# A change to a kernel

A Trainium2 kernel in Tile. Each change is traced through the code before it is run; then its result is given, and at the end why.

## The inputs

The reference program's inputs, by name, type and shape:

~~~text
x: float32 [64, 64, 256]
cond_512: float32 [64, 128]
itok_BxS_0_999: int32 [64, 64]
itok_BxS_0_4: int32 [64, 64]
cond_64: float32 [64, 64]
fside_Bx32_0: float32 [64, 32]
mask_BxS_ik0: int32 [64, 64]
L0_cond_down_project: float32 [256, 64]
L0_cond_down_gamma: float32 [128, 64]
L0_cond_down_beta: float32 [128, 64]
L0_cond_up_project: float32 [64, 256]
L0_cond_up_gamma: float32 [128, 256]
L0_cond_up_beta: float32 [128, 256]
L1_cond_W_dec: float32 [128, 7710]
L1_cond_b_dec: float32 [7710]
L1_cond_V: float32 [30, 256]
L2_cond_k_aff_w: float32 [256, 128]
L2_cond_k_aff_b: float32 [256]
L2_cond_k_w: float32 [256, 256]
L2_cond_k_b: float32 [256]
L2_cond_o_aff_w: float32 [256, 128]
L2_cond_o_aff_b: float32 [256]
L2_cond_o_w: float32 [256, 256]
L2_cond_o_b: float32 [256]
L3_cond_pw_g: float32 [250, 256]
L3_cond_pw_b: float32 [250, 256]
L3_cond_cp_g: float32 [5, 256]
L3_cond_cp_b: float32 [5, 256]
L3_cond_tm_g: float32 [5, 256]
L3_cond_tm_b: float32 [5, 256]
L3_cond_ms_g: float32 [3, 256]
L3_cond_ms_b: float32 [3, 256]
L3_cond_mem_W1: float32 [128, 256]
L3_cond_mem_b1: float32 [256]
L3_cond_mem_W2: float32 [256, 256]
L3_cond_mem_b2: float32 [256]
L3_cond_mem_g: float32 [256]
L3_cond_mem_be: float32 [256]
L3_cond_noi_W1: float32 [64, 256]
L3_cond_noi_b1: float32 [256]
L3_cond_noi_W2: float32 [256, 256]
L3_cond_noi_b2: float32 [256]
L3_cond_noi_g: float32 [256]
L3_cond_noi_be: float32 [256]
L3_cond_res_W1: float32 [32, 256]
L3_cond_res_b1: float32 [256]
L3_cond_res_W2: float32 [256, 256]
L3_cond_res_b2: float32 [256]
L3_cond_res_g: float32 [256]
L3_cond_res_be: float32 [256]
L3_cond_int_W1: float32 [1536, 256]
L3_cond_int_b1: float32 [256]
L3_cond_int_W2: float32 [256, 256]
L3_cond_int_b2: float32 [256]
L3_cond_int_g: float32 [256]
L3_cond_int_be: float32 [256]
L3_cond_aw: float32 [6]
~~~

## The kernel

This version passes the check below.

~~~python
from contextlib import ExitStack
import concourse.bass as bass
import concourse.tile as tile
from concourse import mybir
from concourse.masks import make_identity
from concourse._compat import with_exitstack
F32 = mybir.dt.float32
I32 = mybir.dt.int32
AF = mybir.ActivationFunctionType
ALU = mybir.AluOpType
AX = mybir.AxisListType
B, S, D, C = 64, 64, 256, 128
T = B * S
HB = 64
K1, K1P = 30, 32
NH, HD = 16, 16
CH = 512
CB = CH // S
NC = T // CH
PT = 256
PB = PT // S
ROLL = 9
EPS2 = 1e-8
EPS3 = 1e-5
COLS = ["k_b", "o_b", "k_aff_b", "o_aff_b", "mem_b1", "noi_b1", "res_b1", "int_b1"]
def view(ap, dims, off=0):
    return bass.AP(ap.tensor, ap.offset + off, [ap.ap[0]] + [list(d) for d in dims])
def rep(ap, n):
    return bass.AP(ap.tensor, ap.offset, [list(d) for d in ap.ap] + [[0, n]])
def over(ap, n):
    return bass.AP(ap.tensor, ap.offset, [list(ap.ap[0]), [0, n]] + [list(d) for d in ap.ap[1:]])
@with_exitstack
def tile_kernel(ctx: ExitStack, tc: tile.TileContext, a: dict, out: bass.AP):
    nc = tc.nc
    mm = nc.tensor.matmul
    const = ctx.enter_context(tc.tile_pool(name="const", bufs=1))
    ps = ctx.enter_context(tc.tile_pool(name="ps", bufs=6, space=bass.MemoryType.PSUM))
    ps_av = ctx.enter_context(tc.tile_pool(name="ps_av", bufs=2, space=bass.MemoryType.PSUM))
    xin = ctx.enter_context(tc.tile_pool(name="xin", bufs=3))
    tabp = ctx.enter_context(tc.tile_pool(name="tab", bufs=2))
    def bank(name):
        return ps.tile([128, 512], F32, tag="bank", name=name)
    def load(pool, name, src, shape, dtype=F32, eng=None):
        t = pool.tile(shape, dtype, tag=name, name=name)
        (eng or nc.sync).dma_start(t, src)
        return t
    ident = const.tile([128, 128], F32, tag="ident", name="ident")
    make_identity(nc, ident)
    neghalf = const.tile([128, 2], F32, tag="neghalf", name="neghalf")
    nc.gpsimd.memset(neghalf, -0.5)
    ones = const.tile([128, HB], F32, tag="ones", name="ones")
    nc.gpsimd.memset(ones, 1.0)
    onesz = const.tile([128, 2, 128], F32, tag="onesz", name="onesz")
    nc.gpsimd.memset(onesz, 0.0)
    nc.gpsimd.memset(onesz[0:HB, 0, :], 1.0)
    nc.gpsimd.memset(onesz[HB:128, 1, :], 1.0)
    upz = const.tile([128, 2, D], F32, tag="upz", name="upz")
    nc.gpsimd.memset(upz, 0.0)
    condT = load(const, "condT", a["condT"], [128, B])
    cols = load(const, "cols", a["cols"], [128, len(COLS), 2])
    dp = load(const, "dp", a["down_project"].rearrange("(k p) h -> p k h", p=128), [128, 2, HB])
    nc.sync.dma_start(upz[0:HB, 0, :], a["up_project"])
    nc.sync.dma_start(upz[HB:128, 1, :], a["up_project"])
    col = {n: cols[:, i, :] for i, n in enumerate(COLS)}
    U = const.tile([128, 2, B, K1P], F32, tag="U", name="U")
    nc.gpsimd.memset(U, 0.0)
    ubias = const.tile([K1P, B], F32, tag="ubias", name="ubias")
    V = const.tile([K1P, D], F32, tag="V", name="V")
    nc.gpsimd.memset(V, 0.0)
    nc.gpsimd.memset(ubias, 0.0)
    G = const.tile([128, NC, 2, PB], F32, tag="G", name="G")
    ugT = const.tile([128, 2, B], F32, tag="ugT", name="ugT")
    ubT = const.tile([128, 2, B], F32, tag="ubT", name="ubT")
    style = {n: const.tile([128, 2, B], F32, tag=f"style_{n}", name=f"style_{n}") for n in "ko"}
    demod = {n: const.tile([128, 2, B], F32, tag=f"demod_{n}", name=f"demod_{n}") for n in "ko"}
    wT = {n: const.tile([128, 2, D], F32, tag=f"w_{n}", name=f"w_{n}") for n in "ko"}
    W1 = {n: const.tile([128, 2, D], F32, tag=f"W1_{n}", name=f"W1_{n}") for n in "htsx"}
    bigtab = const.tile([B + 8, D], F32, tag="bigtab", name="bigtab")
    ids = load(const, "ids", a["ids"], [128, 3, T // 128], I32)
    evals = load(const, "evals", a["evals"], [B + 8, 1])
    xTd = a["xT"].rearrange("(k p) t -> p k t", p=128)
    def load_x(c):
        x = xin.tile([128, 2, CH], F32, tag="x", name=f"x_{c}")
        nc.sync.dma_start(x, xTd[:, :, c * CH : (c + 1) * CH])
        return x
    def gather(P):
        pw = tabp.tile([128, 2, 2 * D], F32, tag="pw", name=f"pw_{P}")
        cg = tabp.tile([128, 2, 2 * D], F32, tag="cg", name=f"cg_{P}")
        mg = tabp.tile([128, 2, D], F32, tag="mg", name=f"mg_{P}")
        for t in range(2):
            for i, (dst, tab) in enumerate(((pw, "pw_tab"), (cg, "cg_tab"), (mg, "ms_tab"))):
                nc.gpsimd.indirect_dma_start(
                    out=dst[:, t, :], out_offset=None, in_=a[tab],
                    in_offset=bass.IndirectOffsetOnAxis(ap=ids[:, i, 2 * P + t : 2 * P + t + 1], axis=0))
        ei = tabp.tile([B + 8, PT], I32, tag="ei", name=f"ei_{P}")
        nc.sync.dma_start(ei[B : B + 5, :], a["comp"][P * PT : (P + 1) * PT].partition_broadcast(5))
        nc.sync.dma_start(ei[B + 5 : B + 8, :], a["mask"][P * PT : (P + 1) * PT].partition_broadcast(3))
        oh = tabp.tile([B + 8, PT], F32, tag="oh", name=f"oh_{P}")
        nc.gpsimd.tensor_copy(oh[0:B, :].rearrange("p (b s) -> p b s", s=S), rep(ident[0:B, P * PB : (P + 1) * PB], S))
        nc.vector.tensor_scalar(oh[B : B + 8, :], ei[B : B + 8, :], evals[B : B + 8, :], None, ALU.is_equal)
        return pw, cg, mg, oh
    with tc.tile_pool(name="setup", bufs=1) as sp, tc.tile_pool(name="stmp", bufs=2) as st:
        down_gamma = load(sp, "down_gamma", a["down_gamma"], [128, HB])
        down_beta = load(sp, "down_beta", a["down_beta"], [128, HB])
        up_gamma = load(sp, "up_gamma", a["up_gamma"], [128, D])
        up_beta = load(sp, "up_beta", a["up_beta"], [128, D])
        W_dec = sp.tile([128, (D + 1) * K1], F32, tag="W_dec", name="W_dec")
        half = 128 * K1
        nc.scalar.dma_start(W_dec[:, 0:half], a["W_dec"][:, 0:half])
        nc.scalar.dma_start(W_dec[:, half:], a["W_dec"][:, half:])
        bdec = load(sp, "bdec", a["b_dec"][0 : D * K1].rearrange("(c p k) -> p c k", p=128, k=K1), [128, 2, K1])
        bdecl = load(sp, "bdecl", a["b_dec"][D * K1 :].rearrange("(k o) -> k o", o=1), [K1, 1])
        nc.sync.dma_start(V[0:K1, :], a["V"])
        xs = {c: load_x(c) for c in range(2)}
        tabs = {0: gather(0)}
        aff = {n: load(sp, f"aff_{n}", a[f"{n}_aff_wT"], [128, D]) for n in "ko"}
        for n in "ko":
            nc.sync.dma_start(wT[n], a[f"{n}_wT"].rearrange("(k p) o -> p k o", p=128))
        condH = condT.rearrange("m (c h b) -> m c h b", h=2, b=PB)
        pg = bank("pg")
        for i, w in enumerate((down_gamma, down_beta)):
            for h in range(2):
                mm(pg[h * HB : (h + 1) * HB, i * 32 : (i + 1) * 32].rearrange("p (c b) -> p c b", b=PB),
                   w, condH[:, :, h, :], start=True, stop=True)
            nc.vector.tensor_copy(G[:, :, i, :], pg[:, i * 32 : (i + 1) * 32].rearrange("p (c b) -> p c b", b=PB))
        for w, dst in ((up_gamma, ugT), (up_beta, ubT)):
            pu = bank("pu")
            for k in range(2):
                mm(pu[:, k * B : (k + 1) * B], w[:, k * 128 : (k + 1) * 128], condT, start=True, stop=True)
            nc.vector.tensor_copy(dst.rearrange("p k b -> p (k b)"), pu[:, 0 : 2 * B])
        Wd = W_dec[:, 0 : D * K1].rearrange("m (c i k) -> m c i k", c=2, k=K1)
        for c in range(2):
            for k0 in range(0, K1, 8):
                n = min(8, K1 - k0)
                pU = bank("pU")
                for k in range(n):
                    mm(pU[:, k * B : (k + 1) * B], Wd[:, c, :, k0 + k], condT, start=True, stop=True)
                nc.vector.tensor_tensor(
                    U[:, c, :, k0 : k0 + n].rearrange("p b k -> p k b"),
                    pU[:, 0 : n * B].rearrange("p (k b) -> p k b", b=B),
                    rep(bdec[:, c, k0 : k0 + n], B), ALU.add)
        pub = bank("pub")
        mm(pub[0:K1, 0:B], W_dec[:, D * K1 :], condT, start=True, stop=True)
        nc.vector.tensor_scalar(ubias[0:K1, :], pub[0:K1, 0:B], bdecl, None, ALU.add)
        for n in "ko":
            pst = bank("pst")
            for k in range(2):
                mm(pst[:, k * B : (k + 1) * B], aff[n][:, k * 128 : (k + 1) * 128], condT, start=True, stop=True)
            nc.vector.tensor_tensor(style[n], pst[:, 0 : 2 * B].rearrange("p (k b) -> p k b", b=B),
                                    rep(col[f"{n}_aff_b"], B), ALU.add)
            sq = st.tile([128, 2, B], F32, tag="sq", name="sq")
            nc.vector.tensor_tensor(sq, style[n], style[n], ALU.mult)
            wsq = st.tile([128, 2, D], F32, tag="wsq", name="wsq")
            nc.vector.tensor_tensor(wsq, wT[n], wT[n], ALU.mult)
            pd = bank("pd")
            for o in range(2):
                for k in range(2):
                    mm(pd[:, o * B : (o + 1) * B], wsq[:, k, o * 128 : (o + 1) * 128], sq[:, k, :],
                       start=(k == 0), stop=(k == 1))
            ve = st.tile([128, 2 * B], F32, tag="ve", name="ve")
            nc.vector.tensor_scalar(ve, pd[:, 0 : 2 * B], EPS2, None, ALU.add)
            r0 = st.tile([128, 2 * B], F32, tag="r0", name="r0")
            nc.scalar.activation(r0, ve, AF.Sqrt)
            nc.vector.reciprocal(r0, r0)
            nc.vector.tensor_tensor(ve, ve, r0, ALU.mult)
            nc.vector.tensor_tensor(ve, ve, r0, ALU.mult)
            nc.vector.tensor_scalar(ve, ve, -0.5, 1.5, ALU.mult, ALU.add)
            nc.vector.tensor_tensor(demod[n].rearrange("p k b -> p (k b)"), ve, r0, ALU.mult)
        aw = load(sp, "aw", a["aw"].partition_broadcast(128), [128, 6])
        amax = sp.tile([128, 1], F32, tag="amax", name="amax")
        nc.vector.tensor_reduce(amax, aw, AX.X, ALU.max)
        nc.vector.tensor_scalar(aw, aw, amax, None, ALU.subtract)
        nc.scalar.activation(aw, aw, AF.Exp)
        asum = sp.tile([128, 1], F32, tag="asum", name="asum")
        nc.vector.tensor_reduce(asum, aw, AX.X, ALU.add)
        nc.vector.reciprocal(asum, asum)
        nc.vector.tensor_scalar(aw, aw, asum, None, ALU.mult)
        W1r = load(sp, "W1r", a["int_W1"].rearrange("(n p) o -> p n o", p=128), [128, 12, D], eng=nc.scalar)
        blk = {}
        for i, n in enumerate(("h", "t", "m", "n", "r", "s")):
            dst = W1[n] if n in W1 else W1r[:, 2 * i : 2 * i + 2, :]
            nc.vector.tensor_scalar(dst, W1r[:, 2 * i : 2 * i + 2, :], aw[:, i : i + 1], None, ALU.mult)
            blk[n] = dst
        nc.vector.tensor_tensor(W1["x"], blk["m"], blk["n"], ALU.add)
        nc.vector.tensor_tensor(W1["x"], W1["x"], blk["r"], ALU.add)
        rows = load(sp, "rows", a["rows"].rearrange("n d -> (n d)").partition_broadcast(B), [B, 9 * D], eng=nc.scalar)
        names, blocks = ("mem", "noi", "res"), "mnr"
        src, w1, w2, hs, ys, vT = ({} for _ in range(6))
        for m, sname, kdim in (("mem", "condT", C), ("noi", "cond64T", 64), ("res", "fsideT", 32)):
            src[m] = condT if m == "mem" else load(sp, sname, a[sname], [kdim, B], eng=nc.scalar)
            w1[m] = load(sp, f"{m}_W1", a[f"{m}_W1"], [kdim, D], eng=nc.scalar)
            w2[m] = load(sp, f"{m}_W2", a[f"{m}_W2"].rearrange("(k p) o -> p k o", p=128), [128, 2, D], eng=nc.scalar)
        for m in names:
            ph = bank(f"ph_{m}")
            hs[m] = sp.tile([128, 2, B], F32, tag=f"hs_{m}", name=f"hs_{m}")
            for o in range(2):
                mm(ph[:, o * B : (o + 1) * B], w1[m][:, o * 128 : (o + 1) * 128], src[m], start=True, stop=True)
            for o in range(2):
                nc.scalar.activation(hs[m][:, o, :], ph[:, o * B : (o + 1) * B], AF.Silu, bias=col[f"{m}_b1"][:, o : o + 1])
        for i, m in enumerate(names):
            py = bank(f"py_{m}")
            for k in range(2):
                mm(py[0:B, 0:D], hs[m][:, k, :], w2[m][:, k, :], start=(k == 0), stop=(k == 1))
            y = ys[m] = sp.tile([B, D], F32, tag=f"ys_{m}", name=f"ys_{m}")
            nc.vector.tensor_tensor(y, py[0:B, 0:D], rows[:, (3 * i) * D : (3 * i + 1) * D], ALU.add)
            stat = sp.tile([B, 6], F32, tag=f"stat_{m}", name=f"stat_{m}")
            mv = sp.tile([B, 2], F32, tag=f"mv_{m}", name=f"mv_{m}")
            rstd = sp.tile([B, 1], F32, tag=f"rstd_{m}", name=f"rstd_{m}")
            nc.vector.bn_stats(stat, y)
            nc.vector.bn_aggr(mv, stat)
            nc.vector.tensor_scalar(rstd, mv[:, 1:2], EPS3, None, ALU.add)
            nc.gpsimd.tensor_tensor(rstd, rstd, neghalf[0:B, 0:1], ALU.pow)
            nc.vector.tensor_scalar(y, y, mv[:, 0:1], rstd, ALU.subtract, ALU.mult)
            nc.vector.tensor_tensor(y, y, rows[:, (3 * i + 1) * D : (3 * i + 2) * D], ALU.mult)
            nc.vector.tensor_tensor(y, y, rows[:, (3 * i + 2) * D : (3 * i + 3) * D], ALU.add)
        for m in names:
            pt = bank(f"pt_{m}")
            for k in range(2):
                nc.tensor.transpose(pt[:, k * B : (k + 1) * B], ys[m][:, k * 128 : (k + 1) * 128], ident[0:B, 0:B])
            vT[m] = sp.tile([128, 2, B], F32, tag=f"vT_{m}", name=f"vT_{m}")
            nc.vector.tensor_copy(vT[m].rearrange("p k b -> p (k b)"), pt[:, 0 : 2 * B])
        pbt = bank("pbt")
        for i, m in enumerate(names):
            for k in range(2):
                mm(pbt[0:B, 0:D], vT[m][:, k, :], blk[blocks[i]][:, k, :], start=(i == 0 and k == 0), stop=(i == 2 and k == 1))
        betas = load(sp, "betas", a["betas"].rearrange("n (k p) e -> p n k e", p=128), [128, 3, 2, 8])
        for i, n in enumerate("hts"):
            for k in range(2):
                mm(pbt[B : B + 8, 0:D], betas[:, i, k, :], W1[n][:, k, :],
                   start=(i == 0 and k == 0), stop=(i == 2 and k == 1))
        nc.vector.tensor_copy(bigtab, pbt[0 : B + 8, 0:D])
    wk = ctx.enter_context(tc.tile_pool(name="wk", bufs=2))
    W2 = load(const, "W2", a["int_W2"].rearrange("(k p) o -> p k o", p=128), [128, 2, D], eng=nc.scalar)
    irow = load(const, "irow", a["int_rows"].rearrange("n d -> (n d)").partition_broadcast(128), [128, 3 * D], eng=nc.scalar)
    b2r, gr, ber = (irow[:, i * D : (i + 1) * D] for i in range(3))
    def bt(ap):
        return ap.rearrange("p k (b s) -> p k b s", s=S)
    def layers01(c, x, kx):
        b0 = c * CB
        p1 = bank(f"p1_{c}")
        for i in range(2):
            for h in range(2):
                for k in range(2):
                    mm(p1[h * HB : (h + 1) * HB, i * 256 : (i + 1) * 256], dp[:, k, :] if i == 0 else ones,
                       x[:, k, h * 256 : (h + 1) * 256], start=(k == 0), stop=(k == 1))
        dn = wk.tile([128, 2, PT], F32, tag="dn", name=f"dn_{c}", bufs=1)
        nc.vector.tensor_tensor(
            dn.rearrange("p i (b s) -> p i b s", s=S), p1.rearrange("p (i b s) -> p i b s", i=2, s=S),
            rep(G[:, c, :, :], S), ALU.mult)
        act = wk.tile([128, PT], F32, tag="act", name=f"act_{c}")
        nc.vector.tensor_tensor(act, dn[:, 0, :], dn[:, 1, :], ALU.add)
        nc.scalar.activation(act, act, AF.Relu)
        yield
        t1 = wk.tile([128, 2, CH], F32, tag="t4", name=f"t1_{c}")
        for d in range(2):
            pu = bank(f"pu_{c}_{d}")
            for h in range(2):
                mm(pu[:, h * 256 : (h + 1) * 256], upz[:, h, d * 128 : (d + 1) * 128], act, start=True, stop=True)
            for b in range(CB):
                nc.scalar.activation(t1[:, d, b * S : (b + 1) * S], pu[:, b * S : (b + 1) * S], AF.Copy,
                                     scale=ugT[:, d, b0 + b : b0 + b + 1])
            yield
        pr = bank(f"pr_{c}")
        for h in range(2):
            mm(pr[:, h * 256 : (h + 1) * 256], onesz[:, h, :], act, start=True, stop=True)
        t2 = wk.tile([128, 2, CH], F32, tag="t4", name=f"t2_{c}")
        nc.vector.tensor_tensor(bt(t2), over(pr.rearrange("p (b s) -> p b s", s=S), 2),
                                rep(ubT[:, :, b0 : b0 + CB], S), ALU.mult)
        nc.vector.scalar_tensor_tensor(x, x, 2.0, t1, ALU.mult, ALU.add)
        nc.vector.tensor_tensor(x, x, t2, ALU.add)
        yield
        py = bank(f"py_{c}")
        for b in range(CB):
            for k in range(2):
                mm(py[0:K1P, b * S : (b + 1) * S], U[:, k, b0 + b, :], x[:, k, b * S : (b + 1) * S],
                   start=(k == 0), stop=(k == 1))
        y = wk.tile([K1P, CH], F32, tag="y1", name=f"y1_{c}")
        nc.vector.tensor_tensor(y.rearrange("p (b s) -> p b s", s=S), py[0:K1P, :].rearrange("p (b s) -> p b s", s=S),
                                rep(ubias[:, b0 : b0 + CB], S), ALU.add)
        yield
        for d in range(2):
            pz = bank(f"pz_{c}_{d}")
            mm(pz, V[:, d * 128 : (d + 1) * 128], y, start=True, stop=True)
            nc.vector.tensor_tensor(x[:, d, :], x[:, d, :], pz, ALU.add)
        yield
        xs = wk.tile([128, 2, CH], F32, tag="t4", name=f"xs_{c}")
        nc.vector.tensor_tensor(bt(xs), bt(x), rep(style["k"][:, :, b0 : b0 + CB], S), ALU.mult)
        kT = wk.tile([128, 2, CH], F32, tag="t4", name=f"kT_{c}")
        for o in range(2):
            pk = bank(f"pk_{c}_{o}")
            for k in range(2):
                mm(pk, wT["k"][:, k, o * 128 : (o + 1) * 128], xs[:, k, :], start=(k == 0), stop=(k == 1))
            for b in range(CB):
                nc.scalar.activation(kT[:, o, b * S : (b + 1) * S], pk[:, b * S : (b + 1) * S], AF.Identity,
                                     scale=demod["k"][:, o, b0 + b : b0 + b + 1], bias=col["k_b"][:, o : o + 1])
            yield
        for p in range(2):
            pt = bank(f"pt_{c}_{p}")
            for t in range(2):
                for o in range(2):
                    nc.tensor.transpose(pt[:, t * 256 + o * 128 : t * 256 + (o + 1) * 128],
                                        kT[:, o, p * PT + t * 128 : p * PT + (t + 1) * 128], ident)
            kk = wk.tile([128, 2, 2, D], F32, tag="kx", name=f"kx_{c}_{p}", bufs=3)
            nc.scalar.copy(kk, view(pt, [[256, 2], [0, 2], [1, 256]]))
            kx[2 * c + p] = kk
            yield
    def attention(P, kx, pavs):
        F = wk.tile([128, 2, NH, 2 * NH], F32, tag="F", name=f"F_{P}")
        for t in range(2):
            prod = wk.tile([128, 9, D], F32, tag="prodS", name=f"prodS_{P}_{t}", bufs=1)
            nc.vector.tensor_tensor(prod, view(kx, [[0, 9], [1, D]], t * 512 + 7 * HD),
                                    view(kx, [[HD, 9], [1, D]], t * 512 + 7 * HD), ALU.mult)
            nc.vector.tensor_reduce(F[:, t, 7:16, 0:NH], prod.rearrange("p r (n d) -> p r n d", d=HD), AX.X, ALU.add)
            yield
        nc.scalar.copy(F[:, :, 8:15, NH : 2 * NH], F[:, :, 8:15, 0:NH])
        for r in range(1, 8):
            nc.scalar.copy(F[:, :, 7 - r, 0:NH], F[:, :, 7 + r, NH - r : 2 * NH - r])
        Fm = F[:, :, :, 0:NH]
        mx = wk.tile([128, 2, NH], F32, tag="mx", name=f"mx_{P}")
        nc.vector.tensor_reduce(mx, Fm.rearrange("p t q n -> p t n q"), AX.X, ALU.max)
        E = wk.tile([128, 2, NH, NH], F32, tag="E", name=f"E_{P}")
        nc.vector.tensor_tensor(E, Fm, view(mx, [[NH, 2], [0, NH], [1, NH]]), ALU.subtract)
        nc.scalar.activation(E, E, AF.Exp, scale=1.0 / 4.0)
        sm = wk.tile([128, 2, NH], F32, tag="sm", name=f"sm_{P}")
        nc.vector.tensor_reduce(sm, E.rearrange("p t q n -> p t n q"), AX.X, ALU.add)
        nc.vector.reciprocal(sm, sm)
        nc.vector.tensor_tensor(E, E, view(sm, [[NH, 2], [0, NH], [1, NH]]), ALU.mult)
        yield
        pav = pavs[P] = ps_av.tile([128, 2 * D], F32, tag="av", name=f"pav_{P}")
        QG = 4
        for g in range(NH // QG):
            pr = wk.tile([128, QG, 2, D], F32, tag="prodA", name=f"prodA_{P}_{g}", bufs=3)
            for t in range(2):
                nc.vector.tensor_tensor(
                    view(pr, [[2 * D, QG], [HD, NH], [1, HD]], t * D),
                    view(E, [[NH, QG], [1, NH], [0, HD]], t * NH * NH + g * QG * NH),
                    view(kx, [[HD, QG], [HD, NH], [1, HD]], t * 512 + g * QG * HD), ALU.mult)
            for q in range(QG):
                mm(pav, ident, pr[:, q, :, :].rearrange("p t d -> p (t d)"),
                   start=(g == 0 and q == 0), stop=(g == NH // QG - 1 and q == QG - 1))
            yield
    def stats(x, name):
        st = wk.tile([128, 2, 6], F32, tag="st", name=f"st_{name}")
        mv = wk.tile([128, 2, 2], F32, tag="mv", name=f"mv_{name}", bufs=4)
        rs = wk.tile([128, 2], F32, tag="rs", name=f"rs_{name}", bufs=4)
        for t in range(2):
            nc.vector.bn_stats(st[:, t, :], x[:, t, :])
            nc.vector.bn_aggr(mv[:, t, :], st[:, t, :])
        nc.vector.tensor_scalar(rs, mv[:, :, 1], EPS3, None, ALU.add)
        nc.gpsimd.tensor_tensor(rs, rs, neghalf[:, 0:2], ALU.pow)
        return mv, rs
    def layers23(P, x, pav, tabs):
        pw, cg, mg, oh = tabs
        b0 = P * PB
        xp = x[:, :, (P % 2) * PT : (P % 2 + 1) * PT]
        av = wk.tile([128, 2, D], F32, tag="av", name=f"av_{P}")
        nc.scalar.copy(av.rearrange("p t d -> p (t d)"), pav)
        pa = bank(f"pa_{P}")
        for o in range(2):
            for t in range(2):
                nc.tensor.transpose(pa[:, o * PT + t * 128 : o * PT + (t + 1) * 128], av[:, t, o * 128 : (o + 1) * 128], ident)
        aS = wk.tile([128, 2, PT], F32, tag="aS", name=f"aS_{P}")
        nc.vector.tensor_tensor(bt(aS), pa.rearrange("p (k b s) -> p k b s", k=2, s=S),
                                rep(style["o"][:, :, b0 : b0 + PB], S), ALU.mult)
        yield
        po = bank(f"po_{P}")
        for o in range(2):
            for k in range(2):
                mm(po[:, o * PT : (o + 1) * PT], wT["o"][:, k, o * 128 : (o + 1) * 128], aS[:, k, :],
                   start=(k == 0), stop=(k == 1))
        ot = wk.tile([128, 2, PT], F32, tag="ot", name=f"ot_{P}", bufs=1)
        for o in range(2):
            for b in range(PB):
                nc.scalar.activation(ot[:, o, b * S : (b + 1) * S], po[:, o * PT + b * S : o * PT + (b + 1) * S],
                                     AF.Identity, scale=demod["o"][:, o, b0 + b : b0 + b + 1],
                                     bias=col["o_b"][:, o : o + 1])
        nc.vector.tensor_tensor(xp, xp, ot, ALU.add)
        yield
        px = bank(f"px_{P}")
        for t in range(2):
            for k in range(2):
                nc.tensor.transpose(px[:, t * D + k * 128 : t * D + (k + 1) * 128], xp[:, k, t * 128 : (t + 1) * 128], ident)
        xt = wk.tile([128, 2, D], F32, tag="xt", name=f"xt_{P}")
        nc.scalar.copy(xt.rearrange("p t d -> p (t d)"), px)
        mv, rs = stats(xt, f"x_{P}")
        yield
        xh = wk.tile([128, 2, D], F32, tag="xh", name=f"xh_{P}")
        for t in range(2):
            nc.vector.tensor_scalar(xh[:, t, :], xt[:, t, :], mv[:, t, 0:1], rs[:, t : t + 1], ALU.subtract, ALU.mult)
        h, tm = pw[:, :, 0:D], cg[:, :, D : 2 * D]
        nc.vector.tensor_tensor(h, h, xh, ALU.mult)
        nc.vector.tensor_tensor(h, h, pw[:, :, D : 2 * D], ALU.add)
        nc.vector.tensor_tensor(tm, tm, xh, ALU.mult)
        nc.vector.tensor_tensor(mg, mg, xh, ALU.mult)
        yield
        mv, rs = stats(h, f"h_{P}")
        for t in range(2):
            nc.vector.tensor_scalar(h[:, t, :], h[:, t, :], mv[:, t, 0:1], rs[:, t : t + 1], ALU.subtract, ALU.mult)
        nc.vector.tensor_tensor(h, h, cg[:, :, 0:D], ALU.mult)
        yield
        fT = {"x": xp}
        for n, src in (("t", tm), ("s", mg), ("h", h)):
            pf = bank(f"pf{n}_{P}")
            for k in range(2):
                for t in range(2):
                    nc.tensor.transpose(pf[:, k * PT + t * 128 : k * PT + (t + 1) * 128], src[:, t, k * 128 : (k + 1) * 128], ident)
            f = wk.tile([128, 2, PT], F32, tag=f"f{n}", name=f"f{n}_{P}")
            nc.scalar.copy(f.rearrange("p k t -> p (k t)"), pf)
            fT[n] = f
            yield
        ph = bank(f"ph_{P}")
        hs = wk.tile([128, 2, PT], F32, tag="hs", name=f"hs_{P}")
        for o in range(2):
            po_ = ph[:, o * PT : (o + 1) * PT]
            mm(po_, bigtab[:, o * 128 : (o + 1) * 128], oh, start=True, stop=False)
            for n in "xtsh":
                for k in range(2):
                    mm(po_, W1[n][:, k, o * 128 : (o + 1) * 128], fT[n][:, k, :], start=False, stop=(n == "h" and k == 1))
            nc.scalar.activation(hs[:, o, :], po_, AF.Silu, bias=col["int_b1"][:, o : o + 1])
            yield
        pq = bank(f"pq_{P}")
        for t in range(2):
            for k in range(2):
                mm(pq[:, t * D : (t + 1) * D], hs[:, k, t * 128 : (t + 1) * 128], W2[:, k, :], start=(k == 0), stop=(k == 1))
        y = wk.tile([128, 2, D], F32, tag="y3", name=f"y3_{P}")
        nc.vector.tensor_tensor(y, pq.rearrange("p (t d) -> p t d", t=2), over(b2r, 2), ALU.add)
        yield
        nc.vector.tensor_tensor(xt, xt, over(ber, 2), ALU.add)
        mv, rs = stats(y, f"y_{P}")
        for t in range(2):
            nc.vector.scalar_tensor_tensor(y[:, t, :], y[:, t, :], mv[:, t, 0:1], gr, ALU.subtract, ALU.mult)
            nc.vector.scalar_tensor_tensor(y[:, t, :], y[:, t, :], rs[:, t : t + 1], xt[:, t, :], ALU.mult, ALU.add)
        nc.scalar.dma_start(out[P * PT : (P + 1) * PT, :].rearrange("(t p) d -> p t d", p=128), y)
    def together(*parts):
        order = sorted(((i + 0.5) / n, j) for j, (_, n, _) in enumerate(parts) for i in range(n))
        for _, j in order:
            next(parts[j][0], None)
        for steps, _, ends in parts:
            if ends:
                for _ in steps:
                    pass
    N01, N23, NATT = 10, 12, 8
    kxs, pavs = {}, {}
    together((layers01(0, xs[0], kxs), N01, True))
    for P in range(2 * NC + 1):
        c = P // 2
        parts = []
        if P < 2 * NC:
            if P + 1 < 2 * NC:
                tabs[P + 1] = gather(P + 1)
            if P % 2 == 1 and c + 2 < NC:
                xs[c + 2] = load_x(c + 2)
            parts.append((attention(P, kxs.pop(P), pavs), NATT, True))
            if c + 1 < NC:
                if P % 2 == 0:
                    ahead = layers01(c + 1, xs[c + 1], kxs)
                parts.append((ahead, N01 // 2, P % 2 == 1))
        if P > 0:
            parts.append((layers23(P - 1, xs[(P - 1) // 2], pavs.pop(P - 1), tabs.pop(P - 1)), N23, True))
        together(*parts)
def kernel(**inputs):
    import numpy as np
    import concourse.bacc as bacc
    from concourse.bass_utils import run_bass_kernel_spmd
    def l(n, name):
        return np.asarray(inputs[f"L{n}_cond_{name}"])
    def inp(name):
        return np.asarray(inputs[name])
    def column(v):
        return v.reshape(2, 128).T
    heads = (np.arange(NH) + ROLL) % NH
    rolled = (heads[:, None] * HD + np.arange(HD)[None, :]).reshape(-1)
    pid, comp, mask = (inp(n).reshape(-1) for n in ("itok_BxS_0_999", "itok_BxS_0_4", "mask_BxS_ik0"))
    vectors = {
        "k_b": l(2, "k_b")[rolled], "o_b": l(2, "o_b"), "k_aff_b": l(2, "k_aff_b"), "o_aff_b": l(2, "o_aff_b"),
        "mem_b1": l(3, "mem_b1"), "noi_b1": l(3, "noi_b1"), "res_b1": l(3, "res_b1"), "int_b1": l(3, "int_b1"),
    }
    betas = np.zeros((3, D, 8), np.float32)
    betas[0, :, 0:5] = l(3, "cp_b").T
    betas[1, :, 0:5] = l(3, "tm_b").T
    betas[2, :, 5:8] = l(3, "ms_b").T
    evals = np.zeros((B + 8, 1), np.float32)
    evals[B:, 0] = [0, 1, 2, 3, 4, 0, 1, 2]
    arrays = {
        "xT": inp("x").reshape(T, D).T,
        "condT": inp("cond_512").T,
        "cond64T": inp("cond_64").T,
        "fsideT": inp("fside_Bx32_0").T,
        "ids": np.stack([v.reshape(T // 128, 128).T for v in (pid, comp, mask)], 1),
        "comp": comp,
        "mask": mask,
        "cols": np.stack([column(vectors[n]) for n in COLS], 1),
        "down_project": l(0, "down_project"), "down_gamma": l(0, "down_gamma"), "down_beta": l(0, "down_beta"),
        "up_project": l(0, "up_project"), "up_gamma": l(0, "up_gamma"), "up_beta": l(0, "up_beta"),
        "W_dec": l(1, "W_dec"), "b_dec": l(1, "b_dec"), "V": l(1, "V"),
        "k_aff_wT": l(2, "k_aff_w").T, "o_aff_wT": l(2, "o_aff_w").T,
        "k_wT": l(2, "k_w")[rolled].T, "o_wT": l(2, "o_w").T,
        "mem_W1": l(3, "mem_W1"), "mem_W2": l(3, "mem_W2"),
        "noi_W1": l(3, "noi_W1"), "noi_W2": l(3, "noi_W2"),
        "res_W1": l(3, "res_W1"), "res_W2": l(3, "res_W2"),
        "rows": np.stack([l(3, f"{m}_{v}") for m in ("mem", "noi", "res") for v in ("b2", "g", "be")]),
        "int_W1": l(3, "int_W1"), "int_W2": l(3, "int_W2"),
        "int_rows": np.stack([l(3, "int_b2"), l(3, "int_g"), l(3, "int_be")]),
        "aw": l(3, "aw"),
        "pw_tab": np.concatenate([l(3, "pw_g"), l(3, "pw_b")], 1),
        "cg_tab": np.concatenate([l(3, "cp_g"), l(3, "tm_g")], 1),
        "ms_tab": l(3, "ms_g"),
        "betas": betas,
        "evals": evals,
    }
    nc = bacc.Bacc("TRN2", target_bir_lowering=False, num_devices=1)
    sent, aps = {}, {}
    for name, v in arrays.items():
        v = np.ascontiguousarray(v)
        sent[f"in_{name}"] = v
        aps[name] = nc.dram_tensor(f"in_{name}", v.shape, mybir.dt.from_np(v.dtype), kind="ExternalInput").ap()
    o = nc.dram_tensor("out_x", (T, D), F32, kind="ExternalOutput").ap()
    with tile.TileContext(nc) as tc:
        tile_kernel(tc, aps, o)
    r = run_bass_kernel_spmd(nc, [sent], core_ids=[0])
    return r.results[0]["out_x"].reshape(B, S, D)
~~~

## The check

Each version is built for the chip and then run in the instruction-level simulator with its race detector on. The run must end, and the outputs must be finite and agree with the reference within bounds. A version can fail by a data race, a semaphore race, a deadlock, NaN or inf, wrong values, a read of memory that it has not written, or a refusal by the build. The simulator fills memory that was never written with NaN and refuses most reads of bytes that still belong to an earlier tile. Tile gives a tile its slot at its first write; tiles of one tag take their slots in the order in which the code first writes them, while other ready work may be reordered; a deadlock over slots is found when the kernel is built.

## Change 1, to the kernel above

~~~diff
--- before.py
+++ after.py
@@ -19,7 +19,7 @@
 NC = T // CH
 PT = 256
 PB = PT // S
-ROLL = 9
+NG = 32
 EPS2 = 1e-8
 EPS3 = 1e-5
 COLS = ["k_b", "o_b", "k_aff_b", "o_aff_b", "mem_b1", "noi_b1", "res_b1", "int_b1"]
@@ -34,9 +34,11 @@
     nc = tc.nc
     mm = nc.tensor.matmul
     const = ctx.enter_context(tc.tile_pool(name="const", bufs=1))
-    ps = ctx.enter_context(tc.tile_pool(name="ps", bufs=6, space=bass.MemoryType.PSUM))
-    ps_av = ctx.enter_context(tc.tile_pool(name="ps_av", bufs=2, space=bass.MemoryType.PSUM))
-    xin = ctx.enter_context(tc.tile_pool(name="xin", bufs=3))
+    ps = ctx.enter_context(tc.tile_pool(name="ps", bufs=5, space=bass.MemoryType.PSUM))
+    ps_s = ctx.enter_context(tc.tile_pool(name="ps_s", bufs=2, space=bass.MemoryType.PSUM))
+    ps_v = ctx.enter_context(tc.tile_pool(name="ps_v", bufs=1, space=bass.MemoryType.PSUM))
+    dram = ctx.enter_context(tc.tile_pool(name="dram", bufs=8, space=bass.MemoryType.DRAM))
+    xin = ctx.enter_context(tc.tile_pool(name="xin", bufs=5))
     tabp = ctx.enter_context(tc.tile_pool(name="tab", bufs=2))
     def bank(name):
         return ps.tile([128, 512], F32, tag="bank", name=name)
@@ -56,6 +58,11 @@
     nc.gpsimd.memset(onesz[HB:128, 1, :], 1.0)
     upz = const.tile([128, 2, D], F32, tag="upz", name="upz")
     nc.gpsimd.memset(upz, 0.0)
+    mask8 = load(const, "mask8", a["mask8"], [128, 8])
+    kz = [const.tile([128, 32 * NG + 16], F32, tag=f"kz{i}", name=f"kz{i}") for i in range(2)]
+    vz = [const.tile([128, 32 * NG + 16], F32, tag=f"vz{i}", name=f"vz{i}") for i in range(3)]
+    for t in kz + vz:
+        nc.gpsimd.memset(t, 0.0)
     condT = load(const, "condT", a["condT"], [128, B])
     cols = load(const, "cols", a["cols"], [128, len(COLS), 2])
     dp = load(const, "dp", a["down_project"].rearrange("(k p) h -> p k h", p=128), [128, 2, HB])
@@ -111,7 +118,7 @@
         bdec = load(sp, "bdec", a["b_dec"][0 : D * K1].rearrange("(c p k) -> p c k", p=128, k=K1), [128, 2, K1])
         bdecl = load(sp, "bdecl", a["b_dec"][D * K1 :].rearrange("(k o) -> k o", o=1), [K1, 1])
         nc.sync.dma_start(V[0:K1, :], a["V"])
-        xs = {c: load_x(c) for c in range(2)}
+        xs = {c: load_x(c) for c in range(3)}
         tabs = {0: gather(0)}
         aff = {n: load(sp, f"aff_{n}", a[f"{n}_aff_wT"], [128, D]) for n in "ko"}
         for n in "ko":
@@ -274,7 +281,7 @@
             for k in range(2):
                 mm(py[0:K1P, b * S : (b + 1) * S], U[:, k, b0 + b, :], x[:, k, b * S : (b + 1) * S],
                    start=(k == 0), stop=(k == 1))
-        y = wk.tile([K1P, CH], F32, tag="y1", name=f"y1_{c}")
+        y = wk.tile([K1P, CH], F32, tag="y1", name=f"y1_{c}", bufs=1)
         nc.vector.tensor_tensor(y.rearrange("p (b s) -> p b s", s=S), py[0:K1P, :].rearrange("p (b s) -> p b s", s=S),
                                 rep(ubias[:, b0 : b0 + CB], S), ALU.add)
         yield
@@ -295,50 +302,96 @@
                                      scale=demod["k"][:, o, b0 + b : b0 + b + 1], bias=col["k_b"][:, o : o + 1])
             yield
         for p in range(2):
+            P = 2 * c + p
             pt = bank(f"pt_{c}_{p}")
             for t in range(2):
                 for o in range(2):
                     nc.tensor.transpose(pt[:, t * 256 + o * 128 : t * 256 + (o + 1) * 128],
                                         kT[:, o, p * PT + t * 128 : p * PT + (t + 1) * 128], ident)
-            kk = wk.tile([128, 2, 2, D], F32, tag="kx", name=f"kx_{c}_{p}", bufs=3)
-            nc.scalar.copy(kk, view(pt, [[256, 2], [0, 2], [1, 256]]))
-            kx[2 * c + p] = kk
+            kk = wk.tile([128, 2, 2, D], F32, tag="kk", name=f"kk_{P}")
+            ptv = pt.rearrange("p (t h d) -> p t h d", t=2, d=HD)
+            for t in range(2):
+                nc.scalar.copy(kk[:, t, 0, :].rearrange("p (d h) -> p d h", h=NH), ptv[:, t].rearrange("p h d -> p d h"))
+            nc.scalar.copy(kk[:, :, 1, :], pt.rearrange("p (t f) -> p t f", t=2))
+            kd = dram.tile([PT, 2, D], F32, tag="kd", name=f"kd_{P}")
+            nc.sync.dma_start(kd.rearrange("(t p) i f -> p t i f", p=128), kk)
+            kx[P] = kd
             yield
-    def attention(P, kx, pavs):
-        F = wk.tile([128, 2, NH, 2 * NH], F32, tag="F", name=f"F_{P}")
-        for t in range(2):
-            prod = wk.tile([128, 9, D], F32, tag="prodS", name=f"prodS_{P}_{t}", bufs=1)
-            nc.vector.tensor_tensor(prod, view(kx, [[0, 9], [1, D]], t * 512 + 7 * HD),
-                                    view(kx, [[HD, 9], [1, D]], t * 512 + 7 * HD), ALU.mult)
-            nc.vector.tensor_reduce(F[:, t, 7:16, 0:NH], prod.rearrange("p r (n d) -> p r n d", d=HD), AX.X, ALU.add)
-            yield
-        nc.scalar.copy(F[:, :, 8:15, NH : 2 * NH], F[:, :, 8:15, 0:NH])
-        for r in range(1, 8):
-            nc.scalar.copy(F[:, :, 7 - r, 0:NH], F[:, :, 7 + r, NH - r : 2 * NH - r])
-        Fm = F[:, :, :, 0:NH]
-        mx = wk.tile([128, 2, NH], F32, tag="mx", name=f"mx_{P}")
-        nc.vector.tensor_reduce(mx, Fm.rearrange("p t q n -> p t n q"), AX.X, ALU.max)
-        E = wk.tile([128, 2, NH, NH], F32, tag="E", name=f"E_{P}")
-        nc.vector.tensor_tensor(E, Fm, view(mx, [[NH, 2], [0, NH], [1, NH]]), ALU.subtract)
+    def blocks(z):
+        return view(z, [[32, NG], [1, 16]], 16)
+    def fetch(P, kd):
+        kzv, vzv = blocks(kz[P % 2]), blocks(vz[P % 3])
+        for q in range(4):
+            for l in range(2):
+                b = q * 2 + l
+                nc.sync.dma_start(
+                    kzv[b * 16 : (b + 1) * 16],
+                    bass.AP(kd.tensor, kd.offset + (q * 64 + l) * 2 * D, [[NH, HD], [2 * 2 * D, NG], [1, NH]]))
+        for cc in range(4):
+            for l in range(2):
+                b = cc * 2 + l
+                nc.sync.dma_start(
+                    vzv[b * 16 : (b + 1) * 16],
+                    bass.AP(kd.tensor, kd.offset + b * 2 * D + D, [[HD, NH], [8 * 2 * D, NG], [1, HD]]))
+    def expand(eng, dst, src):
+        for b in range(8):
+            if eng is nc.scalar:
+                nc.scalar.activation(dst[:, :, b, :], src, AF.Copy, scale=mask8[:, b : b + 1])
+            else:
+                eng.tensor_scalar(dst[:, :, b, :], src, mask8[:, b : b + 1], None, ALU.mult)
+    def scores(P, ats):
+        kzt = kz[P % 2]
+        kb = wk.tile([128, NG, 8, 16], F32, tag="kb", name=f"kb_{P}", bufs=1)
+        expand(nc.scalar, kb, blocks(kzt))
+        yield
+        pS = ps_s.tile([128, 512], F32, tag="pS", name=f"pS_{P}")
+        for r in range(4):
+            for h in range(2):
+                for cc in range(4):
+                    g = h * 16 + r * 4 + cc
+                    mm(pS[32 * cc : 32 * cc + 32, r * 128 : (r + 1) * 128],
+                       kzt[:, g * 32 + 16 : g * 32 + 48] if h == 0 else kzt[:, g * 32 : g * 32 + 32],
+                       kb[:, g, :, :].rearrange("p b j -> p (b j)"), start=(h == 0), stop=(h == 1))
+            if r % 2 == 1:
+                yield
+        pSv = pS.rearrange("p (g j) -> p g j", j=NH)
+        mx = wk.tile([128, NG], F32, tag="mx", name=f"mx_{P}")
+        nc.vector.tensor_reduce(mx, pSv, AX.X, ALU.max)
+        E = wk.tile([128, NG, NH], F32, tag="E", name=f"E_{P}")
+        nc.vector.tensor_tensor(E, pSv, rep(mx, NH), ALU.subtract)
         nc.scalar.activation(E, E, AF.Exp, scale=1.0 / 4.0)
-        sm = wk.tile([128, 2, NH], F32, tag="sm", name=f"sm_{P}")
-        nc.vector.tensor_reduce(sm, E.rearrange("p t q n -> p t n q"), AX.X, ALU.add)
+        sm = wk.tile([128, NG], F32, tag="sm", name=f"sm_{P}")
+        nc.vector.tensor_reduce(sm, E, AX.X, ALU.add)
         nc.vector.reciprocal(sm, sm)
-        nc.vector.tensor_tensor(E, E, view(sm, [[NH, 2], [0, NH], [1, NH]]), ALU.mult)
-        yield
-        pav = pavs[P] = ps_av.tile([128, 2 * D], F32, tag="av", name=f"pav_{P}")
-        QG = 4
-        for g in range(NH // QG):
-            pr = wk.tile([128, QG, 2, D], F32, tag="prodA", name=f"prodA_{P}_{g}", bufs=3)
-            for t in range(2):
-                nc.vector.tensor_tensor(
-                    view(pr, [[2 * D, QG], [HD, NH], [1, HD]], t * D),
-                    view(E, [[NH, QG], [1, NH], [0, HD]], t * NH * NH + g * QG * NH),
-                    view(kx, [[HD, QG], [HD, NH], [1, HD]], t * 512 + g * QG * HD), ALU.mult)
-            for q in range(QG):
-                mm(pav, ident, pr[:, q, :, :].rearrange("p t d -> p (t d)"),
-                   start=(g == 0 and q == 0), stop=(g == NH // QG - 1 and q == QG - 1))
-            yield
+        nc.vector.tensor_tensor(E, E, rep(sm, NH), ALU.mult)
+        yield
+        at = ats[P] = wk.tile([128, NG, NH], F32, tag="at", name=f"at_{P}", bufs=1)
+        nc.vector.transpose(at.rearrange("p g i -> p (g i)"), E.rearrange("p g j -> p (g j)"))
+        yield
+    def values(P, at, aTs):
+        vzt = vz[P % 3]
+        ab = wk.tile([128, NG, 8, 16], F32, tag="ab", name=f"ab_{P}", bufs=1)
+        expand(nc.vector, ab, at)
+        yield
+        pv = ps_v.tile([128, 512], F32, tag="pv", name=f"pv_{P}")
+        for r in range(4):
+            for h in range(2):
+                for q in range(4):
+                    g = q * 8 + h * 4 + r
+                    mm(pv[32 * q : 32 * q + 32, r * 128 : (r + 1) * 128],
+                       vzt[:, g * 32 + 16 : g * 32 + 48] if h == 0 else vzt[:, g * 32 : g * 32 + 32],
+                       ab[:, r * 8 + q * 2 + h, :, :].rearrange("p b i -> p (b i)"), start=(h == 0), stop=(h == 1))
+            if r % 2 == 1:
+                yield
+        av = wk.tile([128, NH, NG], F32, tag="av", name=f"av_{P}", bufs=1)
+        nc.scalar.copy(av, pv.rearrange("p (w i) -> p i w", i=NH))
+        ad = dram.tile([D, PT], F32, tag="ad", name=f"ad_{P}")
+        for b in range(8):
+            nc.sync.dma_start(
+                bass.AP(ad.tensor, ad.offset + b * 32, [[PT, HD], [HD * PT, NH], [1, 32]]), av[b * 16 : (b + 1) * 16])
+        aT = aTs[P] = wk.tile([128, 2, PT], F32, tag="aT", name=f"aT_{P}")
+        nc.sync.dma_start(aT, ad.rearrange("(k p) t -> p k t", p=128))
+        yield
     def stats(x, name):
         st = wk.tile([128, 2, 6], F32, tag="st", name=f"st_{name}")
         mv = wk.tile([128, 2, 2], F32, tag="mv", name=f"mv_{name}", bufs=4)
@@ -349,19 +402,12 @@
         nc.vector.tensor_scalar(rs, mv[:, :, 1], EPS3, None, ALU.add)
         nc.gpsimd.tensor_tensor(rs, rs, neghalf[:, 0:2], ALU.pow)
         return mv, rs
-    def layers23(P, x, pav, tabs):
+    def layers23(P, x, aT, tabs):
         pw, cg, mg, oh = tabs
         b0 = P * PB
         xp = x[:, :, (P % 2) * PT : (P % 2 + 1) * PT]
-        av = wk.tile([128, 2, D], F32, tag="av", name=f"av_{P}")
-        nc.scalar.copy(av.rearrange("p t d -> p (t d)"), pav)
-        pa = bank(f"pa_{P}")
-        for o in range(2):
-            for t in range(2):
-                nc.tensor.transpose(pa[:, o * PT + t * 128 : o * PT + (t + 1) * 128], av[:, t, o * 128 : (o + 1) * 128], ident)
-        aS = wk.tile([128, 2, PT], F32, tag="aS", name=f"aS_{P}")
-        nc.vector.tensor_tensor(bt(aS), pa.rearrange("p (k b s) -> p k b s", k=2, s=S),
-                                rep(style["o"][:, :, b0 : b0 + PB], S), ALU.mult)
+        aS = wk.tile([128, 2, PT], F32, tag="aS", name=f"aS_{P}", bufs=1)
+        nc.vector.tensor_tensor(bt(aS), bt(aT), rep(style["o"][:, :, b0 : b0 + PB], S), ALU.mult)
         yield
         po = bank(f"po_{P}")
         for o in range(2):
@@ -384,7 +430,7 @@
         nc.scalar.copy(xt.rearrange("p t d -> p (t d)"), px)
         mv, rs = stats(xt, f"x_{P}")
         yield
-        xh = wk.tile([128, 2, D], F32, tag="xh", name=f"xh_{P}")
+        xh = wk.tile([128, 2, D], F32, tag="xh", name=f"xh_{P}", bufs=1)
         for t in range(2):
             nc.vector.tensor_scalar(xh[:, t, :], xt[:, t, :], mv[:, t, 0:1], rs[:, t : t + 1], ALU.subtract, ALU.mult)
         h, tm = pw[:, :, 0:D], cg[:, :, D : 2 * D]
@@ -409,7 +455,7 @@
             fT[n] = f
             yield
         ph = bank(f"ph_{P}")
-        hs = wk.tile([128, 2, PT], F32, tag="hs", name=f"hs_{P}")
+        hs = wk.tile([128, 2, PT], F32, tag="hs", name=f"hs_{P}", bufs=1)
         for o in range(2):
             po_ = ph[:, o * PT : (o + 1) * PT]
             mm(po_, bigtab[:, o * 128 : (o + 1) * 128], oh, start=True, stop=False)
@@ -439,24 +485,32 @@
             if ends:
                 for _ in steps:
                     pass
-    N01, N23, NATT = 10, 12, 8
-    kxs, pavs = {}, {}
+    N01, N23, NS, NV = 10, 12, 5, 4
+    NP = 2 * NC
+    kxs, ats, aTs = {}, {}, {}
     together((layers01(0, xs[0], kxs), N01, True))
-    for P in range(2 * NC + 1):
-        c = P // 2
+    together((layers01(1, xs[1], kxs), N01, True))
+    fetch(0, kxs.pop(0))
+    for i in range(NP + 2):
         parts = []
-        if P < 2 * NC:
-            if P + 1 < 2 * NC:
-                tabs[P + 1] = gather(P + 1)
-            if P % 2 == 1 and c + 2 < NC:
-                xs[c + 2] = load_x(c + 2)
-            parts.append((attention(P, kxs.pop(P), pavs), NATT, True))
-            if c + 1 < NC:
-                if P % 2 == 0:
-                    ahead = layers01(c + 1, xs[c + 1], kxs)
-                parts.append((ahead, N01 // 2, P % 2 == 1))
-        if P > 0:
-            parts.append((layers23(P - 1, xs[(P - 1) // 2], pavs.pop(P - 1), tabs.pop(P - 1)), N23, True))
+        if i + 1 < NP:
+            fetch(i + 1, kxs.pop(i + 1))
+        if i < NP:
+            c = i // 2 + 2
+            if i % 2 == 0 and c + 1 < NC:
+                xs[c + 1] = load_x(c + 1)
+            parts.append((scores(i, ats), NS, True))
+            if c < NC:
+                if i % 2 == 0:
+                    ahead = layers01(c, xs[c], kxs)
+                parts.append((ahead, N01 // 2, i % 2 == 1))
+        if 0 < i <= NP:
+            if i < NP:
+                tabs[i] = gather(i)
+            parts.append((values(i - 1, ats.pop(i - 1), aTs), NV, True))
+        if i > 1:
+            P = i - 2
+            parts.append((layers23(P, xs[P // 2], aTs.pop(P), tabs.pop(P)), N23, True))
         together(*parts)
 def kernel(**inputs):
     import numpy as np
@@ -468,11 +522,9 @@
         return np.asarray(inputs[name])
     def column(v):
         return v.reshape(2, 128).T
-    heads = (np.arange(NH) + ROLL) % NH
-    rolled = (heads[:, None] * HD + np.arange(HD)[None, :]).reshape(-1)
     pid, comp, mask = (inp(n).reshape(-1) for n in ("itok_BxS_0_999", "itok_BxS_0_4", "mask_BxS_ik0"))
     vectors = {
-        "k_b": l(2, "k_b")[rolled], "o_b": l(2, "o_b"), "k_aff_b": l(2, "k_aff_b"), "o_aff_b": l(2, "o_aff_b"),
+        "k_b": l(2, "k_b"), "o_b": l(2, "o_b"), "k_aff_b": l(2, "k_aff_b"), "o_aff_b": l(2, "o_aff_b"),
         "mem_b1": l(3, "mem_b1"), "noi_b1": l(3, "noi_b1"), "res_b1": l(3, "res_b1"), "int_b1": l(3, "int_b1"),
     }
     betas = np.zeros((3, D, 8), np.float32)
@@ -494,7 +546,7 @@
         "up_project": l(0, "up_project"), "up_gamma": l(0, "up_gamma"), "up_beta": l(0, "up_beta"),
         "W_dec": l(1, "W_dec"), "b_dec": l(1, "b_dec"), "V": l(1, "V"),
         "k_aff_wT": l(2, "k_aff_w").T, "o_aff_wT": l(2, "o_aff_w").T,
-        "k_wT": l(2, "k_w")[rolled].T, "o_wT": l(2, "o_w").T,
+        "k_wT": l(2, "k_w").T, "o_wT": l(2, "o_w").T,
         "mem_W1": l(3, "mem_W1"), "mem_W2": l(3, "mem_W2"),
         "noi_W1": l(3, "noi_W1"), "noi_W2": l(3, "noi_W2"),
         "res_W1": l(3, "res_W1"), "res_W2": l(3, "res_W2"),
@@ -507,6 +559,7 @@
         "ms_tab": l(3, "ms_g"),
         "betas": betas,
         "evals": evals,
+        "mask8": (np.arange(128)[:, None] // 16 == np.arange(8)[None, :]).astype(np.float32),
     }
     nc = bacc.Bacc("TRN2", target_bir_lowering=False, num_devices=1)
     sent, aps = {}, {}
~~~

### Trace

1. Hunks in order.
   - `ROLL` goes and `NG = 32` comes. The pools become `ps` 5, `ps_s` 2, `ps_v` 1, `dram` 8 and `xin` 5.
   - New const tiles: `mask8`, two `kz`, three `vz`, with memsets.
   - Three x chunks load in setup; `y1`, `aS`, `xh` and `hs` get `bufs=1`.
   - `layers01` writes K to DRAM tile `kd` in two layouts.
   - `attention` becomes `fetch`, `expand`, `scores` and `values`; `layers23` takes `aT`.
   - The driver becomes a three-stage pipeline, and the host drops the rolled weights and adds `mask8`.

2. Space. PSUM: 5 + 2 + 1 = 8 banks, one per [128,512] F32 tile, which is exactly full. SBUF per partition, small tiles rounded to 32 bytes:
   - const: 65376, including kz 8320, vz 12480 and U 16384.
   - xin: 5 × 4096 = 20480.
   - tab: 2 × 12288 = 24576.
   - wk: dn 2048, act 2048, t4 8192, y1 2048, kk 8192, kb 16384, mx and sm 512, E 4096, at 2048, ab 16384, av 2048, aT 4096, stats 384, aS 2048, ot 2048, xt 4096, xh 2048, the three f tags 12288, hs 2048, y3 4096; together 97152.
   - Total: 207584. The Trainium skill's SBUF page leaves about 208 KiB, 212992, so 5408 bytes remain. Setup needs roughly 80 KB in place of wk.

3. Does `kd` reach `kz` with the right indices? `kk[:, t, 0, :]` holds feature d*16+h and slot 1 holds plain h*16+d. A token row is 512 elements. For q=1, l=1 the source starts at token 65; steps are 16 for d, 1024 (two tokens) for g and 1 for h. So `kz[b*16+d, g, h]` is token 64q+2g+l. At q=3, l=1, g=31 the token is 255, in bounds. For `vz`, b=7, g=31 gives token 7+248=255, offset D picks the plain half, and partition is j. Both fetches fit.

4. Are the gaps of the stationary slices defined? Blocks lie at columns 16+32g to 32+32g. For h=0, g=31 the slice is 1008:1040, ending at the tile width 32*32+16=1040. For h=1, g=16 it is 512:544: gap first, then block. Gaps come from `nc.gpsimd.memset(t, 0.0)`, and fetch never writes them. No NaN enters.

5. Score mapping. `kb` keeps only its own b, so a K=128 product sums 16 d values of one token. `pS[32cc+16h+i, r*128+b*16+j]` has g=16h+4r+cc. First trip r=0, h=0, cc=0: data in rows 0-15, zeros in 16-31; h=1 adds rows 16-31. Last: r=3, h=1, cc=3, g=31.

6. Do the interleaved groups destroy each other? Four `start=(h == 0)` writes go to cc=0..3 before any h=1. The Trainium skill's PSUM page makes the cleared region the bank times the 32-partition quadrants written. Quadrant cc therefore sees start, add, start, add, with each group complete before its next clear. All of these matmuls use K=128, so there are no differing row tiles. The outputs at partition 96 with 32 columns are a column tile; the Trainium skill's TensorE page names 0/32/64/96 as output starts, so the placement is legal there, whatever the builder asks.

7. Softmax and transpose. `pSv` is [128,32,16], reduced over j; the subtraction takes one PSUM tensor and one SBUF tensor. The exponentials are at most 1, and each sum contains a 1. The vector transpose works on 32x32 blocks, as the skill's VectorE page says. Column block m=4r+q has inner index 16l+j, and row within quadrant is 16h+i. The result is `at[32cc+16l+j, 32m+16h+i]`; its group is 8r+2q+h. `values` reads `ab[:, r * 8 + q * 2 + h]`. The score token is 64q+32h+8r+2cc+l; the value group is g=8q+4h+r and 8g+2cc+l equals it. Agreement for all five indices.

8. Output. `pv[32q+16h+d, r*128+b*16+i]` goes to `av[p, i, w]` with w=8r+b. DMA number 2q+h writes offset 32(2q+h), d step 256, i step 4096, w step 1. This is row 16i+d, token 32(2q+h)+w, the layout `aT` loads. The old head roll only rotated the summed-over head; the query head was (7+n+9)%16=n, so removing it together in weight and bias changes no sum.

9. Buffer reuse at iteration i=4. `fetch(5)` writes `kz[1]`, last read by `scores(3)` one iteration before, and `vz[2]`, last read by `values(2)` at i=3. `values(3)` reads `vz[0]` and `scores(4)` reads `kz[0]`. Three vz suffice; Tile orders each reuse after its readers and each matmul after its DMA.

10. Slot cycles. `at` has one slot: `scores(i)` writes it at fraction 0.9, while `values(i-1)` expands the old one at 0.125. `ab` and `kb` free on earlier matmuls. x: at i=4 chunk 5 needs chunk 0's slot, whose last reader is `layers23(1)` at i=3. Tab: `gather(2)` at i=2 is written before `layers23(0)` in code, with two slots. Does it block? `layers23(0)` needs tabs 0, aT 0 and x 0, none behind tabs 2, so it is ready work that can go ahead and release the slot. Banks: each of the five frees on a copy or add whose other inputs are earlier. No cycle.

11. Pipeline ends. Prologue fills kd 0 to 3; i=0 fetches 1 and starts chunk 2, finished at i=1 and first fetched at i=3. At i=16 only `values(15)` and `layers23(14)` run; at i=17 `layers23(15)`. Yield counts 5 and 4 match `NS` and `NV`, and `ends` drains the rest. Each pop finds its key.

12. Engine legality. `expand` uses a [128,1] scale on ScalarE and VectorE, on SBUF tiles. PSUM is read only by ScalarE and VectorE. DRAM tiles are written and read by `nc.sync` through `kd.tensor` and `ad.tensor`, so Tile sees writer and reader of the same tile.

13. Weighing. The riskiest accesses are the quadrant-interleaved matmuls, closed by the per-quadrant clear, and the DRAM round trip, closed by Tile's dependencies on the tile. The column tile at partition 96 and the 5408-byte margin leave residual risk of a refusal. The forecast is that it passes.

Verdict before the run: it passes the check (chance of passing: 71 in 100).

### Result

The version passed the check. It also gave the right result on a Trainium2 chip.

## Why change 1 passed

A near version was refused by the build:

~~~text
ValueError: Not enough space for pool "wk" with 138.875 kb per partition, max_allocated=0 in MemoryType.SB. There was 80.3125 kb per partition left
  Pool allocated at kernel.py:240
  line 566, in kernel: tile_kernel(tc, aps, o)
~~~

From that version to this one (the hunks that bear on the fault; 2 others are left out):

~~~diff
--- before.py
+++ after.py
@@ -38,6 +38,6 @@
     ps_s = ctx.enter_context(tc.tile_pool(name="ps_s", bufs=2, space=bass.MemoryType.PSUM))
     ps_v = ctx.enter_context(tc.tile_pool(name="ps_v", bufs=1, space=bass.MemoryType.PSUM))
-    dram = ctx.enter_context(tc.tile_pool(name="dram", bufs=3, space=bass.MemoryType.DRAM))
-    xin = ctx.enter_context(tc.tile_pool(name="xin", bufs=6))
+    dram = ctx.enter_context(tc.tile_pool(name="dram", bufs=8, space=bass.MemoryType.DRAM))
+    xin = ctx.enter_context(tc.tile_pool(name="xin", bufs=5))
     tabp = ctx.enter_context(tc.tile_pool(name="tab", bufs=2))
     def bank(name):
@@ -60,7 +60,6 @@
     nc.gpsimd.memset(upz, 0.0)
     mask8 = load(const, "mask8", a["mask8"], [128, 8])
-    NZ = 3
-    kz = [const.tile([128, NG, 48], F32, tag=f"kz{i}", name=f"kz{i}") for i in range(NZ)]
-    vz = [const.tile([128, NG, 48], F32, tag=f"vz{i}", name=f"vz{i}") for i in range(NZ)]
+    kz = [const.tile([128, 32 * NG + 16], F32, tag=f"kz{i}", name=f"kz{i}") for i in range(2)]
+    vz = [const.tile([128, 32 * NG + 16], F32, tag=f"vz{i}", name=f"vz{i}") for i in range(3)]
     for t in kz + vz:
         nc.gpsimd.memset(t, 0.0)
@@ -283,5 +282,5 @@
                 mm(py[0:K1P, b * S : (b + 1) * S], U[:, k, b0 + b, :], x[:, k, b * S : (b + 1) * S],
                    start=(k == 0), stop=(k == 1))
-        y = wk.tile([K1P, CH], F32, tag="y1", name=f"y1_{c}")
+        y = wk.tile([K1P, CH], F32, tag="y1", name=f"y1_{c}", bufs=1)
         nc.vector.tensor_tensor(y.rearrange("p (b s) -> p b s", s=S), py[0:K1P, :].rearrange("p (b s) -> p b s", s=S),
                                 rep(ubias[:, b0 : b0 + CB], S), ALU.add)
@@ -338,7 +341,7 @@
                 eng.tensor_scalar(dst[:, :, b, :], src, mask8[:, b : b + 1], None, ALU.mult)
     def scores(P, ats):
-        kzt = kz[P % NZ]
-        kb = wk.tile([128, NG, 8, 16], F32, tag="kb", name=f"kb_{P}")
-        expand(nc.scalar, kb, kzt[:, :, 16:32])
+        kzt = kz[P % 2]
+        kb = wk.tile([128, NG, 8, 16], F32, tag="kb", name=f"kb_{P}", bufs=1)
+        expand(nc.scalar, kb, blocks(kzt))
         yield
         pS = ps_s.tile([128, 512], F32, tag="pS", name=f"pS_{P}")
@@ -363,10 +366,10 @@
         nc.vector.tensor_tensor(E, E, rep(sm, NH), ALU.mult)
         yield
-        at = ats[P] = wk.tile([128, NG, NH], F32, tag="at", name=f"at_{P}")
+        at = ats[P] = wk.tile([128, NG, NH], F32, tag="at", name=f"at_{P}", bufs=1)
         nc.vector.transpose(at.rearrange("p g i -> p (g i)"), E.rearrange("p g j -> p (g j)"))
         yield
     def values(P, at, aTs):
-        vzt = vz[P % NZ]
-        ab = wk.tile([128, NG, 8, 16], F32, tag="ab", name=f"ab_{P}")
+        vzt = vz[P % 3]
+        ab = wk.tile([128, NG, 8, 16], F32, tag="ab", name=f"ab_{P}", bufs=1)
         expand(nc.vector, ab, at)
         yield
@@ -377,9 +380,9 @@
                     g = q * 8 + h * 4 + r
                     mm(pv[32 * q : 32 * q + 32, r * 128 : (r + 1) * 128],
-                       vzt[:, g, 16:48] if h == 0 else vzt[:, g, 0:32],
+                       vzt[:, g * 32 + 16 : g * 32 + 48] if h == 0 else vzt[:, g * 32 : g * 32 + 32],
                        ab[:, r * 8 + q * 2 + h, :, :].rearrange("p b i -> p (b i)"), start=(h == 0), stop=(h == 1))
             if r % 2 == 1:
                 yield
-        av = wk.tile([128, NH, NG], F32, tag="av", name=f"av_{P}")
+        av = wk.tile([128, NH, NG], F32, tag="av", name=f"av_{P}", bufs=1)
         nc.scalar.copy(av, pv.rearrange("p (w i) -> p i w", i=NH))
         ad = dram.tile([D, PT], F32, tag="ad", name=f"ad_{P}")
@@ -404,5 +407,5 @@
         b0 = P * PB
         xp = x[:, :, (P % 2) * PT : (P % 2 + 1) * PT]
-        aS = wk.tile([128, 2, PT], F32, tag="aS", name=f"aS_{P}")
+        aS = wk.tile([128, 2, PT], F32, tag="aS", name=f"aS_{P}", bufs=1)
         nc.vector.tensor_tensor(bt(aS), bt(aT), rep(style["o"][:, :, b0 : b0 + PB], S), ALU.mult)
         yield
@@ -428,5 +431,5 @@
         mv, rs = stats(xt, f"x_{P}")
         yield
-        xh = wk.tile([128, 2, D], F32, tag="xh", name=f"xh_{P}")
+        xh = wk.tile([128, 2, D], F32, tag="xh", name=f"xh_{P}", bufs=1)
         for t in range(2):
             nc.vector.tensor_scalar(xh[:, t, :], xt[:, t, :], mv[:, t, 0:1], rs[:, t : t + 1], ALU.subtract, ALU.mult)
@@ -453,5 +456,5 @@
             yield
         ph = bank(f"ph_{P}")
-        hs = wk.tile([128, 2, PT], F32, tag="hs", name=f"hs_{P}")
+        hs = wk.tile([128, 2, PT], F32, tag="hs", name=f"hs_{P}", bufs=1)
         for o in range(2):
             po_ = ph[:, o * PT : (o + 1) * PT]
@@ -488,6 +491,9 @@
     together((layers01(0, xs[0], kxs), N01, True))
     together((layers01(1, xs[1], kxs), N01, True))
+    fetch(0, kxs.pop(0))
     for i in range(NP + 2):
         parts = []
+        if i + 1 < NP:
+            fetch(i + 1, kxs.pop(i + 1))
         if i < NP:
             c = i // 2 + 2
~~~

The place that the near version overran is SBUF, and single-buffered tags together with smaller `kz`/`vz` tiles and one x buffer fewer keep it inside. The near version's message settles the amounts: `wk` wanted 138.875 KiB and 80.3125 KiB were left, so it was 58.5625 KiB short.

Putting `bufs=1` on `y1`, `kb`, `at`, `ab`, `av`, `aS`, `xh` and `hs` removes 44 KiB (`kb` and `ab` give 16 each, the others 2 each). That leaves 94.875 KiB, or 97152 bytes.

Replacing six 6144-byte `kz`/`vz` tiles with five of 4160 bytes frees 16064 bytes, and one x buffer fewer frees 4096. Together they free 19.6875 KiB, so 100 KiB remains and `wk` fits with 5248 bytes spare. This rule comes from the message. The skill's SBUF page gives about 208 KiB usable.

With fewer buffers, each fetch must come after the last reader of its tile. `fetch(i + 1, kxs.pop(i + 1))` writes `kz[(i + 1) % 2]` after `scores(i - 1)` and `vz[(i + 1) % 3]` after `values(i - 2)`, both from the previous iteration. `values(i - 1)` and `scores(i)` use other tiles. The refusal precedes any run of the near version, so its three-deep `dram` pool was not run.

The trace in hindsight. Step 2 decided it, with step 9 closing the reuse. Its `wk` sum of 97152 bytes equals the 94.875 KiB derived from the message. Its "5408 bytes remain", repeated in step 13, is false: the message gives 5248. The listed 65376, 20480 and 24576 recount correctly, and no printed line explains the missing 160 bytes.

Step 4's "For h=0, g=31 the slice is 1008:1040" is false, since h=0 never takes g=31. `scores` stops at g=15, slice 496:528, and `values` at g=27, slice 880:912. The zeroed gaps still close the doubt.

Step 10 leaned on the scheduler running `layers23(0)` past the waiting `gather(2)`. The pass settles that and the build doubt about the partition-96 outputs. Step 10's "frees on a copy or add" is too narrow, since the `p1` bank frees on an `ALU.mult` and the `pk` banks on scaled activations; its conclusion of no cycle stands. The reported chip run settles correctness there.

To carry over. When a change adds large double-buffered SBUF tiles, add up every tag times its buffers against what the constant pools leave. Where buffers are then cut, check that the write into each reused tile comes after its last reader.
